# A change to a kernel

A Trainium2 kernel in raw Bass for eight cores. Each change is traced through the code before it is run; then its result is given, and at the end why.

## The inputs

From the reference program:

~~~python
kernel_name = 'mk_seq_postln_d1_jaxref_1024_c6b7c8'
~~~

The reference program's inputs, by name, type and shape, before any split over the cores:

~~~text
L0_attn_x: float32 [8, 2048, 1024]
L0_attn_Wq: float32 [1024, 1024]
L0_attn_bq: float32 [1024]
L0_attn_Wk: float32 [1024, 1024]
L0_attn_bk: float32 [1024]
L0_attn_Wv: float32 [1024, 1024]
L0_attn_bv: float32 [1024]
L0_attn_Wo: float32 [1024, 1024]
L0_attn_bo: float32 [1024]
L0_attn_Wrf: float32 [1, 16, 64, 64]
L0_ffn_base_W: float32 [1024, 1024]
L0_ffn_base_b: float32 [1024]
L0_ffn_disc_mu: float32 [8, 1024]
L0_ffn_disc_sigma: float32 [8, 1024]
L0_ffn_down_W: float32 [8, 1024, 64]
L0_ffn_down_b: float32 [8, 64]
L0_ffn_up_W: float32 [8, 64, 1024]
L0_ffn_up_b: float32 [8, 1024]
L0_ffn_conv_W: float32 [8, 1024, 1024]
L0_ffn_conv_b: float32 [8, 1024]
~~~

## The kernel

This version passes the check below.

~~~python
from contextlib import ExitStack
import numpy as np
import concourse.bass as bass
import concourse.mybir as mybir
from concourse.bass_utils import run_bass_kernel_spmd
F32 = mybir.dt.float32
BF16 = mybir.dt.bfloat16
AF = mybir.ActivationFunctionType
ALU = mybir.AluOpType
AX = mybir.AxisListType
NCORES = 8
L = 2048
D = 1024
C = 8
LT = 16
E = 8
EPS_ATTN = 1e-6
EPS_LN = 1e-5
W3_H = 0
W3_MSEL = 2048
W3_WD = 3072
W3_WU = 3584
W3_CB = 4104
W3_BB = 3072
Y_MSTAT = 3072
Y_MCOLS = 3312
Y_LTERM = 3328
Y_DISC = 3456
Y_MTMP = 3648
S_TOK = 1
S_FT = 10
S_DEN = 11
S_WO = 20
S_ADD = 21
S_RS = 22
S_AP = 23
S_X2T = 24
NSTEP = S_X2T + 31
NST = 9
HELD = (9, 11, 10)
LAST = [9, 11, 10, 0, 1, 12, 2, 3, 13, 4, 5, 14, 6, 7, 15, 8]
PART = (3, 7, 11, 14, 15)
BSTEP = [32, 34, 36, 38, 40, 42, 44, 46, 48, 50, 52, 53]
def build_program():
    nc = bass.Bass("TRN2", target_bir_lowering=False)
    def din(name, shape, dt=F32):
        return nc.dram_tensor(name, shape, dt, kind="ExternalInput").ap()
    xT = din("xT", [128, C * L])
    xtok = din("xtok", [L, D])
    xtok_t = xtok.rearrange("(t p) d -> p t d", p=128)
    wq = din("wq", [128, C * D])
    wk = din("wk", [128, C * D])
    wv = din("wv", [128, C * D])
    wo = din("wo", [128, C * D])
    wbase = din("wbase", [128, C * D])
    w0pair = din("w0pair", [128, C * 128])
    downw = din("downw", [E * 128, C * 64])
    wuaug = din("wuaug", [E * 128, C * 65])
    wct = [din(f"wct{i}", [E * 128, 2 * D]) for i in range(4)]
    smalls = din("smalls", [128, 152])
    rows3 = din("rows3", [1, 3 * D])
    convb = din("convb", [E, D])
    identb = din("identb", [128, 128])
    negmask = din("negmask", [128, 128])
    onesf = din("onesf", [128, 128], F32)
    pidx = din("pidx", [128, 1], F32)
    eidx = din("eidx", [128, 8], F32)
    blk1 = din("blk1", [128, 128], F32)
    indhl = din("indhl", [32, C * 128])
    out = nc.dram_tensor("out", [L, D], F32, kind="ExternalOutput").ap()
    out_t = out.rearrange("(t p) d -> t p d", p=128)
    with ExitStack() as ctx:
        def sb(name, shape, dt=BF16):
            return ctx.enter_context(nc.sbuf_tensor(name, shape, dt))
        def pst(name):
            return ctx.enter_context(nc.psum_tensor(name, [128, 512], F32))
        xt = sb("xt", [128, 16384])
        xr = sb("xr", [128, 16384])
        ekr = sb("ekr", [128, 16384])
        w1 = sb("w1", [128, 8192])
        w2 = sb("w2", [128, 8192])
        w3 = sb("w3", [128, 8192])
        w4 = sb("w4", [128, 8192])
        yt = sb("yt", [128, 8192])
        gt = sb("gt", [128, 8192])
        kring = sb("kring", [128, 3072])
        nring = sb("nring", [128, 1024])
        w0pb = sb("w0pb", [128, C * 128])
        smallsb = sb("smallsb", [128, 152], F32)
        identb_s = sb("identb_s", [128, 128])
        negmask_s = sb("negmask_s", [128, 128])
        onesf_s = sb("onesf_s", [128, 128], F32)
        blk1_s = sb("blk1_s", [128, 128], F32)
        pidx_s = sb("pidx_s", [128, 1], F32)
        eidx_s = sb("eidx_s", [128, 8], F32)
        dcol = sb("dcol", [128, 24], F32)
        dbf = sb("dbf", [128, 16])
        dprow = sb("dprow", [1, 128])
        mx = sb("mx", [128, 128], F32)
        mxhl = sb("mxhl", [128, 256])
        lsum = sb("lsum", [128, 16], F32)
        pick = sb("pick", [128, 32], F32)
        rowidx = sb("rowidx", [128, 1], mybir.dt.uint32)
        expidx = sb("expidx", [128, 1], mybir.dt.uint32)
        bdcol = sb("bdcol", [64, 1], F32)
        lnst = sb("lnst", [128, 80], F32)
        epscol = sb("epscol", [128, 1], F32)
        acc = gt.bitcast(F32)[:, 0:1024]
        acct = [gt.bitcast(F32)[:, 1024 + i * 128:1152 + i * 128] for i in range(2)]
        zst = [yt.bitcast(F32)[:, i * 1024:(i + 1) * 1024] for i in range(3)]
        mstat = yt.bitcast(F32)[:, Y_MSTAT:Y_MSTAT + 240]
        mcols = yt.bitcast(F32)[:, Y_MCOLS:Y_MCOLS + 16]
        lterm = yt.bitcast(F32)[:, Y_LTERM:Y_LTERM + 128]
        discw = yt.bitcast(F32)[:, Y_DISC:Y_DISC + 192]
        mtmp = yt.bitcast(F32)[:, Y_MTMP:Y_MTMP + 64]
        bb = w3.bitcast(F32)[64:65, W3_BB:W3_BB + 1024]
        zf = [w2.bitcast(F32)[:, i * 1024:(i + 1) * 1024] for i in range(4)]
        zf += [w4.bitcast(F32)[:, i * 1024:(i + 1) * 1024] for i in range(4)]
        zf += [ekr.bitcast(F32)[:, i * 1024:(i + 1) * 1024] for i in range(NST - 8)]
        wc = ekr[:, 8192:16384]
        pb = [pst(f"pb{i}") for i in range(8)]
        pbb = [p.bitcast(BF16) for p in pb]
        def sem(name):
            return ctx.enter_context(nc.semaphore(name))
        d_const = sem("d_const")
        d_w0 = sem("d_w0")
        d_ident = sem("d_ident")
        d_wk = [sem(f"d_wk{i}") for i in range(8)]
        d_x0 = [sem(f"d_x0_{i}") for i in range(4)]
        d_xt = [sem(f"d_xt{i}") for i in range(1, 4)]
        d_xr = [sem(f"d_xr{i}") for i in range(4)]
        d_wv = sem("d_wv")
        d_wq = sem("d_wq")
        d_wo = sem("d_wo")
        d_rows = sem("d_rows")
        d_ind = sem("d_ind")
        d_wbase = sem("d_wbase")
        d_bb = sem("d_bb")
        d_wd = sem("d_wd")
        d_wct = [sem(f"d_wct{i}") for i in range(4)]
        d_wu = sem("d_wu")
        d_cb = sem("d_cb")
        d_out = [sem(f"d_out{i}") for i in range(3)]
        k_mm = sem("k_mm")
        ek_mm = sem("ek_mm")
        y_mm = sem("y_mm")
        dcol_mm = sem("dcol_mm")
        z_mm = sem("z_mm")
        drow_mm = sem("drow_mm")
        n_mm = sem("n_mm")
        g_mm = sem("g_mm")
        q_mm = sem("q_mm")
        s_mm = sem("s_mm")
        mxt_mm = sem("mxt_mm")
        st_mm = sem("st_mm")
        den_mm = sem("den_mm")
        wo_mm = sem("wo_mm")
        x2t_mm = sem("x2t_mm")
        loss_mm = sem("loss_mm")
        m_mm = sem("m_mm")
        base_mm = sem("base_mm")
        h_mm = sem("h_mm")
        out_mm = sem("out_mm")
        k_ev = sem("k_ev")
        ek_ex = sem("ek_ex")
        y_ev = sem("y_ev")
        g_eva = sem("g_eva")
        q_ev = sem("q_ev")
        eq_ex = sem("eq_ex")
        den_ln = sem("den_ln")
        rden = sem("rden")
        lna = sem("lna")
        rsa = sem("rsa")
        x2_ap = sem("x2_ap")
        m_ev = sem("m_ev")
        h_ev = sem("h_ev")
        lnb = sem("lnb")
        rsb = sem("rsb")
        o_ap = sem("o_ap")
        v_eps = sem("v_eps")
        v_nz = sem("v_nz")
        k2_sq = sem("k2_sq")
        acc_r = sem("acc_r")
        acc_a = sem("acc_a")
        d_ch = sem("d_ch")
        drow_ev = sem("drow_ev")
        dblk_ev = sem("dblk_ev")
        nt_ev = sem("nt_ev")
        g_evv = sem("g_evv")
        v_disc = sem("v_disc")
        mx_rd = sem("mx_rd")
        mx_hi = sem("mx_hi")
        mx_lo = sem("mx_lo")
        shf_ev = sem("shf_ev")
        res_ad = sem("res_ad")
        bna = sem("bna")
        aga = sem("aga")
        nma = sem("nma")
        x2t_ev = sem("x2t_ev")
        mst_bn = sem("mst_bn")
        m_ch = sem("m_ch")
        l_ch = sem("l_ch")
        e_ch = sem("e_ch")
        v_idx = sem("v_idx")
        v_bd = sem("v_bd")
        v_cb = sem("v_cb")
        mb_ad = sem("mb_ad")
        st_ad = sem("st_ad")
        z_ad = sem("z_ad")
        bnb = sem("bnb")
        agb = sem("agb")
        nmb = sem("nmb")
        phn = sem("phn")
        g_hone = sem("g_hone")
        def kt(i):
            return kring[:, (i % 3) * 512:(i % 3) * 512 + 512]
        def k2(i):
            return kring[:, 1536 + (i % 3) * 512:2048 + (i % 3) * 512]
        def lnd(i):
            return kring.bitcast(F32)[:, (i % 2) * 512:(i % 2) * 512 + 512]
        def rd(i):
            return kring[:, 2048 + (i % 2) * 512:2560 + (i % 2) * 512]
        def shf(ltb):
            return nring[0:32, (ltb % 2) * 512:(ltb % 2) * 512 + 512]
        def qt(i):
            return ekr[:, (i % 12) * 512:(i % 12) * 512 + 512]
        def phi(i):
            return ekr[:, 6144 + (i % 18) * 512:6656 + (i % 18) * 512]
        def dblk(c):
            return ekr[:, 15360 + c * 128:15488 + c * 128]
        def w0(c):
            return w0pb[:, c * 128:c * 128 + 128]
        def x2t(lt, kc):
            b = (lt // 4) * 4096 + kc * 512 + (lt % 4) * 128
            return xt[:, b:b + 128]
        def mxpart(ltb, part):
            m = mxhl[:, (ltb % 2) * 128:(ltb % 2) * 128 + 128]
            return m.rearrange("p (j x) -> p j x", j=4)[:, :, part * 16:part * 16 + 16]
        def ek4(i):
            ltb, c = divmod(i, 8)
            e = ekr[:, ltb * 4096:ltb * 4096 + 4096].rearrange("p (j f) -> p j f", j=4)
            return e[:, :, c * 128:c * 128 + 128]
        def lns(lt):
            return lnst[:, (lt % 4) * 20:(lt % 4) * 20 + 20]
        blk = ctx.enter_context(nc.Block())
        @blk.tensor
        def _(t):
            for i in range(33):
                if i < 32:
                    ltb, c = divmod(i, 8)
                    if i >= 2:
                        t.wait_ge(k_ev, i - 1)
                    if i < 8:
                        t.wait_ge(d_wk[i], 16)
                    elif c == 0:
                        t.wait_ge(d_xt[ltb - 1], 16)
                    for kc in range(C):
                        if i == 0 and kc % 2 == 0:
                            t.wait_ge(d_x0[kc // 2], 16)
                        mm = t.matmul(pb[i % 2][:, 0:512],
                                      w1[:, c * 1024 + kc * 128:c * 1024 + kc * 128 + 128],
                                      xt[:, ltb * 4096 + kc * 512:ltb * 4096 + kc * 512 + 512],
                                      start=(kc == 0), stop=(kc == C - 1))
                    mm.then_inc(k_mm, 1)
                if i >= 1:
                    n = i - 1
                    if n == 0:
                        t.wait_ge(d_w0, 32)
                    t.wait_ge(k2_sq, n + 1)
                    if n >= 2:
                        t.wait_ge(ek_ex, n - 1)
                    for j in range(4):
                        o = pb[2 + n % 2][:, j * 128:j * 128 + 128]
                        t.matmul(o, kt(n)[:, j * 128:j * 128 + 128], w0(n % 8), start=True,
                                 stop=False)
                        mm = t.matmul(o, k2(n)[:, j * 128:j * 128 + 128], negmask_s[:],
                                      start=False, stop=True)
                    mm.then_inc(ek_mm, 1)
            t.wait_ge(ek_ex, 32)
            for g in range(16):
                half, kc = divmod(g, 8)
                if g >= 4:
                    t.wait_ge(y_ev, g - 3)
                for lt in range(LT):
                    if g == 0 and lt % 4 == 0:
                        t.wait_ge(d_xr[lt // 4], 16)
                    mm = t.matmul(pb[g % 4][:, 0:512],
                                  xr[:, lt * 1024 + kc * 128:lt * 1024 + kc * 128 + 128],
                                  ekr[:, lt * 1024 + half * 512:lt * 1024 + half * 512 + 512],
                                  start=(lt == 0), stop=(lt == LT - 1))
                mm.then_inc(y_mm, 1)
                if g == 1:
                    t.wait_ge(acc_a, 24)
                    t.wait_ge(d_const, 80)
                    for c in range(C):
                        mm = t.matmul(pb[4][:, c:c + 1], acc[:, c * 128:c * 128 + 128],
                                      onesf_s[:, 0:1], start=True, stop=True)
                    mm.then_inc(dcol_mm, 1)
                if g == 3:
                    t.wait_ge(d_ch, 1)
                    t.matmul(pb[5][:, 0:8], blk1_s[:], dcol[:, 0:8], start=True,
                             stop=True).then_inc(z_mm, 1)
                if g == 5:
                    t.wait_ge(d_ch, 5)
                    t.wait_ge(d_ident, 16)
                    for c in range(C):
                        t.matmul(pb[6 + c // 4][0:1, (c % 4) * 128:(c % 4) * 128 + 128],
                                 dbf[:, c:c + 1], identb_s[:], start=True, stop=True)
                    t.matmul(pb[4][0:1, 128:256], dbf[:, 8:9], identb_s[:], start=True,
                             stop=True).then_inc(drow_mm, 1)
            t.wait_ge(d_wv, 16)
            t.wait_ge(d_wo, 16)
            t.wait_ge(d_rows, 16)
            t.wait_ge(drow_ev, 1)
            t.wait_ge(y_ev, 16)
            for s in range(C + 1):
                if s < C:
                    if s >= 2:
                        t.wait_ge(nt_ev, s - 1)
                    for kc in range(C):
                        b = kc * 1024 + s * 128
                        t.matmul(pb[s % 2][:, 0:128], w3[:, b:b + 128], yt[:, b:b + 128],
                                 start=(kc == 0), stop=False)
                    t.matmul(pb[s % 2][:, 0:128], kring[0:1, s * 128:s * 128 + 128],
                             kring[0:1, 2048 + s * 128:2176 + s * 128],
                             start=False, stop=True).then_inc(n_mm, 1)
                if s >= 1:
                    c = s - 1
                    t.wait_ge(nt_ev, c + 1)
                    for half in range(2):
                        if c >= 2:
                            t.wait_ge((g_eva, g_evv)[half], c - 1)
                        o = pb[2 + 2 * (c % 2) + half][:, 0:512]
                        mm = t.matmul(o, nring[:, c * 128:c * 128 + 128],
                                      w4[:, c * 1024 + half * 512:c * 1024 + half * 512 + 512],
                                      start=True, stop=(c > 0))
                        if c == 0:
                            mm = t.matmul(o, dprow[:],
                                          kring[0:1, 1024 + half * 512:1536 + half * 512],
                                          start=False, stop=True)
                        mm.then_inc(g_mm, 1)
            def base(lt, oh, bank, alone):
                for kc in range(C):
                    wb = kc * 1024 + oh * 512
                    mm = t.matmul(bank[:, 0:512], x2t(lt, kc), w1[:, wb:wb + 512],
                                  start=(kc == 0), stop=(alone and kc == C - 1))
                return mm
            def base_aside(lt, oh, bank):
                t.wait_ge(x2t_ev, lt + 1)
                base(lt, oh, bank, True).then_inc(base_mm, 1)
            for g in range(NSTEP):
                n = g
                if n < 32:
                    ltb, c = divmod(n, 8)
                    if n == 0:
                        t.wait_ge(d_wq, 16)
                        t.wait_ge(nt_ev, 8)
                    if n >= 2:
                        t.wait_ge(q_ev, n - 1)
                    for kc in range(C):
                        wb = kc * 1024 + c * 128
                        xb = ltb * 4096 + kc * 512
                        mm = t.matmul(pb[n % 2][:, 0:512], w2[:, wb:wb + 128],
                                      xt[:, xb:xb + 512], start=(kc == 0), stop=(kc == C - 1))
                    mm.then_inc(q_mm, 1)
                n = g - S_TOK
                if 0 <= n < 32:
                    t.wait_ge(q_ev, n + 1)
                    if n == 0:
                        t.wait_ge(g_eva, 8)
                        t.wait_ge(g_evv, 8)
                    if n >= 1:
                        t.wait_ge(mx_rd, n)
                    for j in range(4):
                        mm = t.matmul(pb[2][:, j * 128:j * 128 + 128],
                                      qt(n)[:, j * 128:j * 128 + 128], w0(n % 8), start=True,
                                      stop=True)
                    mm.then_inc(s_mm, 1)
                n = g - S_WO
                if 0 <= n < 32:
                    lt, half = divmod(n, 2)
                    if n % 8 == 0:
                        t.wait_ge(phn, n + 8)
                    if n >= 2:
                        t.wait_ge(res_ad, n - 1)
                    for c in range(C):
                        mm = t.matmul(pb[5 + half][:, 0:512],
                                      phi((lt // 4) * 8 + c)[:, (lt % 4) * 128:
                                                             (lt % 4) * 128 + 128],
                                      gt[:, c * 1024 + half * 512:c * 1024 + half * 512 + 512],
                                      start=(c == 0), stop=(c == C - 1))
                    mm.then_inc(wo_mm, 1)
                if g in BSTEP:
                    i = BSTEP.index(g)
                    if i == 0:
                        t.wait_ge(d_wbase, 16)
                        t.wait_ge(q_ev, 32)
                    if i >= 2:
                        t.wait_ge(st_ad, i - 1)
                    base_aside(i // 2, i % 2, pb[i % 2])
                if g % 8 == 1 and 9 <= g <= 33:
                    ltb = (g - 9) // 8
                    t.wait_ge(mx_lo, ltb + 1)
                    if g > S_X2T:
                        t.wait_ge(x2t_ev, (g - S_X2T - 1) // 2 + 1)
                    for j in range(4):
                        b = (ltb % 2) * 128 + j * 32
                        mm = t.transpose(pbb[7][0:32, j * 128:j * 128 + 128], mxhl[:, b:b + 32],
                                         identb_s[:])
                    mm.then_inc(mxt_mm, 1)
                n = g - S_DEN
                if 0 <= n < 32:
                    if n == 0:
                        t.wait_ge(dblk_ev, 1)
                    t.wait_ge(eq_ex, n + 1)
                    if n >= 1:
                        t.wait_ge(den_ln, n)
                    t.matmul(pb[4][:, 0:512], dblk(n % 8), phi(n), start=True,
                             stop=True).then_inc(den_mm, 1)
                n = g - S_FT
                if 0 <= n < 32:
                    ltb, c = divmod(n, 8)
                    if n == 0:
                        t.wait_ge(d_ind, 16)
                    if c == 0:
                        t.wait_ge(shf_ev, ltb + 1)
                    if n >= 1:
                        t.wait_ge(eq_ex, n)
                    t.matmul(pb[3][:, 0:512], w0(c), qt(n), start=True, stop=False)
                    t.matmul(pb[3][:, 0:512], w3[0:32, c * 128:c * 128 + 128], shf(ltb),
                             start=False, stop=True).then_inc(st_mm, 1)
                if g >= S_X2T and (g - S_X2T) % 2 == 0:
                    lt = (g - S_X2T) // 2
                    t.wait_ge(x2_ap, lt + 1)
                    if lt >= 1:
                        t.wait_ge(x2t_ev, lt)
                    t.wait_ge(shf_ev, min(4, (g - 1) // 8))
                    for c in range(C):
                        mm = t.transpose(pbb[7][:, c * 128:c * 128 + 128],
                                         xr[:, lt * 1024 + c * 128:lt * 1024 + c * 128 + 128],
                                         identb_s[:])
                    mm.then_inc(x2t_mm, 1)
            t.wait_ge(mx_rd, 32)
            t.wait_ge(eq_ex, 32)
            base_aside(6, 0, pb[2])
            base_aside(6, 1, pb[3])
            t.wait_ge(den_ln, 32)
            base_aside(7, 0, pb[4])
            t.wait_ge(res_ad, 32)
            t.wait_ge(l_ch, 4)
            t.matmul(pb[6][:, 0:8], onesf_s[:], lsum[:, 0:8], start=True,
                     stop=True).then_inc(loss_mm, 1)
            base_aside(7, 1, pb[5])
            t.wait_ge(st_ad, 14)
            base_aside(8, 0, pb[2])
            base_aside(8, 1, pb[3])
            t.wait_ge(d_wd, 16)
            t.wait_ge(e_ch, 2)
            t.wait_ge(x2t_ev, 16)
            for ltb in range(4):
                if ltb >= 2:
                    t.wait_ge(h_ev, ltb - 1)
                for kc in range(C):
                    mm = t.matmul(pb[6 + ltb % 2][0:64, 0:512],
                                  w3[:, W3_WD + kc * 64:W3_WD + kc * 64 + 64],
                                  xt[:, ltb * 4096 + kc * 512:ltb * 4096 + kc * 512 + 512],
                                  start=(kc == 0), stop=(kc == C - 1))
                mm.then_inc(h_mm, 1)
            for i, n_st in ((0, 12), (2, 16), (1, 18)):
                t.wait_ge(st_ad, n_st)
                for oh in range(2):
                    base(HELD[i], oh, pb[2 * i + oh], False)
            t.wait_ge(d_wu, 16)
            t.wait_ge(h_ev, 4)
            for kc in range(C):
                if kc % 2 == 0:
                    t.wait_ge(d_wct[kc // 2], 16)
                for oh in range(2):
                    mm = t.matmul(pb[6 + oh][0:65, 0:512],
                                  w3[:, W3_WU + kc * 65:W3_WU + kc * 65 + 65],
                                  wc[:, kc * 1024 + oh * 512:kc * 1024 + oh * 512 + 512],
                                  start=(kc == 0), stop=(kc == C - 1))
            mm.then_inc(m_mm, 1)
            for i, lt in enumerate(LAST):
                if i >= 4:
                    t.wait_ge(o_ap, i - 3)
                for oh in range(2):
                    bank = pb[2 * (i % 4) + oh]
                    if lt >= NST:
                        if lt not in HELD:
                            base(lt, oh, bank, False)
                        t.matmul(bank[:, 0:512], identb_s[:],
                                 xr[:, lt * 1024 + oh * 512:lt * 1024 + oh * 512 + 512],
                                 start=False, stop=False)
                    if i == 0 and oh == 0:
                        t.wait_ge(m_ev, 1)
                        t.wait_ge(mb_ad, 1)
                        t.wait_ge(g_hone, 1)
                    mm = t.matmul(bank[:, 0:512], w3[0:65, W3_H + lt * 128:W3_H + lt * 128 + 128],
                                  w3[0:65, W3_MSEL + oh * 512:W3_MSEL + oh * 512 + 512],
                                  start=(lt < NST), stop=True)
                mm.then_inc(out_mm, 1)
        @blk.scalar
        def _(a):
            a.preload_act_table_set("natural_log_exp_and_others")
            a.wait_ge(d_const, 80)
            for i in range(33):
                if i < 32:
                    a.wait_ge(k_mm, i + 1)
                    if i >= 3:
                        a.wait_ge(ek_mm, i - 2)
                    a.activation(kt(i), pb[i % 2][:, 0:512], AF.Identity,
                                 bias=smallsb[:, 8 + i % 8:9 + i % 8], scale=1.0).then_inc(k_ev, 1)
                if i >= 1:
                    n = i - 1
                    a.wait_ge(ek_mm, n + 1)
                    a.activation(ek4(n), pb[2 + n % 2][:].rearrange("p (j f) -> p j f", j=4),
                                 AF.Exp, bias=0.0, scale=1.0).then_inc(ek_ex, 1)
            for g in range(16):
                half, kc = divmod(g, 8)
                a.wait_ge(y_mm, g + 1)
                a.activation(yt[:, kc * 1024 + half * 512:kc * 1024 + half * 512 + 512],
                             pb[g % 4][:, 0:512], AF.Identity, bias=0.0,
                             scale=1.0).then_inc(y_ev, 1)
            for c in range(C):
                a.wait_ge(g_mm, 2 * c + 1)
                a.activation(gt[:, c * 1024:c * 1024 + 512], pb[2 + 2 * (c % 2)][:, 0:512],
                             AF.Identity, bias=0.0, scale=1.0).then_inc(g_eva, 1)
            a.wait_ge(v_eps, 1)
            for g in range(NSTEP):
                lt, odd = divmod(g - S_AP, 2)
                if 0 <= lt < LT and odd == 0:
                    ls = lns(lt)
                    a.wait_ge(nma, lt + 1)
                    a.activation(xr[:, lt * 1024:lt * 1024 + 512], zst[lt % 3][:, 0:512],
                                 AF.Identity, bias=ls[:, 16:17], scale=ls[:, 15:16])
                    a.activation(xr[:, lt * 1024 + 512:lt * 1024 + 1024],
                                 zst[lt % 3][:, 512:1024], AF.Identity, bias=ls[:, 16:17],
                                 scale=ls[:, 15:16]).then_inc(x2_ap, 1)
                n = g
                if n < 32:
                    a.wait_ge(q_mm, n + 1)
                    if n >= 12:
                        a.wait_ge(st_mm, n - 11)
                    a.activation(qt(n), pb[n % 2][:, 0:512], AF.Identity,
                                 bias=smallsb[:, n % 8:n % 8 + 1], scale=1.0).then_inc(q_ev, 1)
                n = g - S_DEN
                if 0 <= n < 32:
                    a.wait_ge(den_mm, n + 1)
                    a.activation(lnd(n), pb[4][:, 0:512], AF.Ln, bias=0.0,
                                 scale=1.0).then_inc(den_ln, 1)
                    a.wait_ge(den_ln, n + 1)
                    if n >= 2:
                        a.wait_ge(phn, n - 1)
                    a.activation(rd(n), lnd(n), AF.Exp, bias=0.0, scale=-1.0).then_inc(rden, 1)
                lt, odd = divmod(g - S_RS, 2)
                if 0 <= lt < LT and odd == 0:
                    ls = lns(lt)
                    a.wait_ge(aga, lt + 1)
                    a.activation(ls[:, 14:15], ls[:, 13:14], AF.Ln, bias=epscol[:],
                                 scale=1.0).then_inc(lna, 1)
                    a.wait_ge(lna, lt + 1)
                    a.activation(ls[:, 15:16], ls[:, 14:15], AF.Exp, bias=0.0,
                                 scale=-0.5).then_inc(rsa, 1)
                n = g - S_FT
                if 0 <= n < 32:
                    a.wait_ge(st_mm, n + 1)
                    if n >= 18:
                        a.wait_ge(wo_mm, (n - 18) // 8 * 8 + 8)
                    a.activation(phi(n), pb[3][:, 0:512], AF.Exp, bias=0.0,
                                 scale=1.0).then_inc(eq_ex, 1)
            a.wait_ge(v_bd, 3)
            for ltb in range(4):
                a.wait_ge(h_mm, ltb + 1)
                a.activation(w3[0:64, W3_H + ltb * 512:W3_H + ltb * 512 + 512],
                             pb[6 + ltb % 2][0:64, 0:512], AF.Relu, bias=bdcol[:],
                             scale=1.0).then_inc(h_ev, 1)
            a.wait_ge(m_mm, 1)
            a.activation(w3[0:64, W3_MSEL:W3_MSEL + 512], pb[6][0:64, 0:512], AF.Identity,
                         bias=0.0, scale=1.0)
            a.activation(w3[0:64, W3_MSEL + 512:W3_MSEL + 1024], pb[7][0:64, 0:512],
                         AF.Identity, bias=0.0, scale=1.0).then_inc(m_ev, 1)
            for i, lt in enumerate(LAST):
                ls = lns(i)
                a.wait_ge(agb, i + 1)
                a.activation(ls[:, 14:15], ls[:, 13:14], AF.Ln, bias=epscol[:],
                             scale=1.0).then_inc(lnb, 1)
                a.wait_ge(lnb, i + 1)
                a.activation(ls[:, 15:16], ls[:, 14:15], AF.Exp, bias=0.0,
                             scale=-0.5).then_inc(rsb, 1)
                a.wait_ge(nmb, i + 1)
                if i >= 3:
                    a.wait_ge(d_out[i % 3], 16 * (i // 3))
                for oh in range(2):
                    x = a.activation(zst[i % 3][:, oh * 512:oh * 512 + 512],
                                     pb[2 * (i % 4) + oh][:, 0:512], AF.Identity,
                                     bias=ls[:, 16:17], scale=ls[:, 15:16])
                x.then_inc(o_ap, 1)
        @blk.vector
        def _(v):
            v.memset(epscol[:], EPS_LN).then_inc(v_eps, 1)
            v.memset(nring[:], 0.0).then_inc(v_nz, 1)
            for i in range(33):
                if i < 32:
                    v.wait_ge(k_ev, i + 1)
                    if i >= 3:
                        v.wait_ge(ek_mm, i - 2)
                    v.tensor_mul(k2(i), kt(i), kt(i)).then_inc(k2_sq, 1)
                if i >= 1:
                    n = i - 1
                    c = n % 8
                    a_c = acc[:, c * 128:c * 128 + 128]
                    v.wait_ge(ek_ex, n + 1)
                    if n < 8:
                        v.tensor_reduce(a_c, ek4(n).rearrange("p j f -> p f j"), AX.X,
                                        ALU.add).then_inc(acc_r, 1)
                    else:
                        v.tensor_reduce(acct[n % 2], ek4(n).rearrange("p j f -> p f j"), AX.X,
                                        ALU.add).then_inc(acc_r, 1)
                        v.wait_ge(acc_r, n + 1)
                        if n >= 16:
                            v.wait_ge(acc_a, n - 15)
                        v.tensor_add(a_c, a_c, acct[n % 2]).then_inc(acc_a, 1)
            v.wait_ge(dcol_mm, 1)
            v.tensor_copy(dcol[:, 0:8], pb[4][:, 0:8]).then_inc(d_ch, 1)
            v.wait_ge(z_mm, 1)
            v.reciprocal(dcol[:, 8:16], pb[5][:, 0:8]).then_inc(d_ch, 1)
            v.wait_ge(d_ch, 2)
            v.tensor_mul(dcol[:, 16:24], dcol[:, 0:8], dcol[:, 8:16]).then_inc(d_ch, 1)
            v.wait_ge(d_ch, 3)
            v.tensor_scalar(dcol[:, 16:24], dcol[:, 16:24], EPS_ATTN, None,
                            ALU.add).then_inc(d_ch, 1)
            v.wait_ge(d_ch, 4)
            v.tensor_copy(dbf[:, 0:8], dcol[:, 0:8])
            v.tensor_copy(dbf[:, 8:16], dcol[:, 16:24]).then_inc(d_ch, 1)
            v.wait_ge(drow_mm, 1)
            v.tensor_copy(kring[0:1, 2048:2560], pb[6][0:1, 0:512])
            v.tensor_copy(kring[0:1, 2560:3072], pb[7][0:1, 0:512])
            v.tensor_scalar(dprow[:], pb[4][0:1, 128:256], 0.5, None,
                            ALU.mult).then_inc(drow_ev, 1)
            v.wait_ge(y_mm, 16)
            for c in range(C):
                x = v.tensor_scalar(dblk(c), blk1_s[:], dcol[:, 16 + c:17 + c], None, ALU.mult)
            x.then_inc(dblk_ev, 1)
            for s in range(C + 1):
                if s < C:
                    c = s
                    if c == 0:
                        v.wait_ge(v_nz, 1)
                    v.wait_ge(n_mm, c + 1)
                    v.tensor_scalar(nring[0:64, c * 128:c * 128 + 64], pb[c % 2][0:64, 0:64],
                                    dcol[0:64, 8 + c:9 + c], None, ALU.mult)
                    v.tensor_scalar(nring[64:128, c * 128 + 64:c * 128 + 128],
                                    pb[c % 2][64:128, 64:128], dcol[64:128, 8 + c:9 + c], None,
                                    ALU.mult).then_inc(nt_ev, 1)
                if s >= 1:
                    c = s - 1
                    v.wait_ge(g_mm, 2 * c + 2)
                    v.tensor_copy(gt[:, c * 1024 + 512:c * 1024 + 1024],
                                  pb[3 + 2 * (c % 2)][:, 0:512]).then_inc(g_evv, 1)
            v.wait_ge(d_const, 80)
            iv3 = discw.rearrange("p (c k e) -> p c k e", c=C, k=3)
            mu3 = smallsb[:, 16:80].rearrange("p (c e) -> p c e", c=C)
            sg3 = smallsb[:, 80:144].rearrange("p (c e) -> p c e", c=C)
            mi3 = mtmp.rearrange("p (c e) -> p c e", c=C)
            v.tensor_mul(iv3[:, :, 0, :], sg3, sg3).then_inc(v_disc, 1)
            v.wait_ge(v_disc, 1)
            v.reciprocal(iv3[:, :, 0, :], iv3[:, :, 0, :]).then_inc(v_disc, 1)
            v.wait_ge(v_disc, 2)
            v.tensor_mul(mi3, mu3, iv3[:, :, 0, :]).then_inc(v_disc, 1)
            v.wait_ge(v_disc, 3)
            v.tensor_mul(iv3[:, :, 2, :], mu3, mi3).then_inc(v_disc, 1)
            v.tensor_scalar(iv3[:, :, 1, :], mi3, -2.0 / 1024.0, None, ALU.mult)
            v.wait_ge(v_disc, 4)
            v.tensor_scalar(iv3[:, :, 0, :], iv3[:, :, 0, :], 1.0 / 1024.0, None, ALU.mult)
            v.tensor_reduce(lsum[:, 8:16], iv3[:, :, 2, :].rearrange("p c e -> p e c"), AX.X,
                            ALU.add).then_inc(v_disc, 1)
            v.wait_ge(v_disc, 5)
            v.tensor_scalar(lsum[:, 8:16], lsum[:, 8:16], 1.0 / 1024.0, None,
                            ALU.mult).then_inc(v_disc, 1)
            def half_aside(i, b):
                lt, oh = divmod(i, 2)
                v.wait_ge(base_mm, i + 1)
                v.tensor_add(zf[lt][:, oh * 512:oh * 512 + 512], pb[b][:, 0:512],
                             xr[:, lt * 1024 + oh * 512:lt * 1024 + oh * 512 + 512]
                             ).then_inc(st_ad, 1)
            pending = []
            for g in range(NSTEP):
                lt, odd = divmod(g - S_AP, 2)
                if 0 <= lt < LT and odd == 0:
                    ls = lns(lt)
                    v.wait_ge(rsa, lt + 1)
                    v.scalar_tensor_tensor(ls[:, 16:17], ls[:, 12:13], -1.0, ls[:, 15:16],
                                           ALU.mult, ALU.mult).then_inc(nma, 1)
                n = g - S_ADD
                if 0 <= n < 32:
                    lt, half = divmod(n, 2)
                    z = zst[lt % 3][:, half * 512:half * 512 + 512]
                    ls = lns(lt)
                    v.wait_ge(wo_mm, n + 1)
                    if lt >= 3:
                        v.wait_ge(x2_ap, lt - 2)
                    v.tensor_add(z, pb[5 + half][:, 0:512],
                                 xr[:, lt * 1024 + half * 512:lt * 1024 + half * 512 + 512]
                                 ).then_inc(res_ad, 1)
                    v.wait_ge(res_ad, n + 1)
                    v.bn_stats(ls[:, half * 6:half * 6 + 6], z).then_inc(bna, 1)
                    if half == 1:
                        v.wait_ge(bna, n + 1)
                        v.bn_aggr(ls[:, 12:14], ls[:, 0:12]).then_inc(aga, 1)
                n = g - S_TOK
                if 0 <= n < 32:
                    ltb, c = divmod(n, 8)
                    m = mx[:, (ltb % 2) * 64:(ltb % 2) * 64 + 64]
                    m4 = m.rearrange("p (j c h) -> p j c h", j=4, c=C)
                    v.wait_ge(s_mm, n + 1)
                    v.tensor_reduce(m4[:, :, c, :],
                                    pb[2][:].rearrange("p (j h f) -> p j h f", j=4, h=2), AX.X,
                                    ALU.max, negate=True).then_inc(mx_rd, 1)
                    if c == 7:
                        m3 = m.rearrange("p (j x) -> p j x", j=4)
                        v.wait_ge(mx_rd, n + 1)
                        if ltb >= 2:
                            v.wait_ge(mxt_mm, ltb - 1)
                        v.tensor_copy(mxpart(ltb, 0), m3).then_inc(mx_hi, 1)
                        v.wait_ge(mx_hi, ltb + 1)
                        v.tensor_sub(mxpart(ltb, 1), m3, mxpart(ltb, 0)).then_inc(mx_lo, 1)
                if g % 8 == 1 and 9 <= g <= 33:
                    ltb = (g - 9) // 8
                    v.wait_ge(mxt_mm, ltb + 1)
                    v.tensor_copy(shf(ltb), pbb[7][0:32, 0:512]).then_inc(shf_ev, 1)
                lt, odd = divmod(g - S_X2T, 2)
                if 0 <= lt < LT and odd == 0:
                    v.wait_ge(x2t_mm, lt + 1)
                    v.tensor_copy(
                        xt[:, (lt // 4) * 4096:(lt // 4) * 4096 + 4096].rearrange(
                            "p (c l) -> p c l", c=C)[:, :, (lt % 4) * 128:(lt % 4) * 128 + 128],
                        pbb[7][:].rearrange("p (c l) -> p c l", c=C)).then_inc(x2t_ev, 1)
                    if lt in PART:
                        pending.extend((c, PART.index(lt)) for c in range(C))
                n = len(pending) if g == NSTEP - 1 else 4 if g >= NSTEP - 3 else 1
                for c, q in pending[:n]:
                    lo = PART[q - 1] + 1 if q else 0
                    b = (lo // 4) * 4096 + c * 512 + (lo % 4) * 128
                    v.wait_ge(x2t_ev, PART[q] + 1)
                    v.bn_stats(mstat[:, c * 30 + q * 6:c * 30 + q * 6 + 6],
                               xt[:, b:b + (PART[q] + 1 - lo) * 128]).then_inc(mst_bn, 1)
                del pending[:n]
                if g - 1 in BSTEP:
                    half_aside(BSTEP.index(g - 1), BSTEP.index(g - 1) % 2)
            v.wait_ge(mst_bn, 40)
            for c in range(C):
                x = v.bn_aggr(mcols[:, c * 2:c * 2 + 2], mstat[:, c * 30:c * 30 + 30])
            x.then_inc(m_ch, 1)
            m3 = mcols.rearrange("p (c k) -> p c k", c=C)
            v.wait_ge(m_ch, 1)
            v.tensor_mul(mtmp[:, 0:8], m3[:, :, 0], m3[:, :, 0]).then_inc(m_ch, 1)
            v.wait_ge(m_ch, 2)
            v.tensor_add(m3[:, :, 1], m3[:, :, 1], mtmp[:, 0:8]).then_inc(m_ch, 1)
            lt4 = lterm.rearrange("p (k c e) -> p k c e", k=2, c=C)
            v.wait_ge(m_ch, 3)
            v.tensor_mul(lt4[:, 0], iv3[:, :, 0, :], m3[:, :, 1:2].to_broadcast([128, C, 8]))
            v.tensor_mul(lt4[:, 1], iv3[:, :, 1, :],
                         m3[:, :, 0:1].to_broadcast([128, C, 8])).then_inc(l_ch, 2)
            v.wait_ge(l_ch, 2)
            v.tensor_reduce(lsum[:, 0:8], lterm.rearrange("p (k e) -> p e k", e=8), AX.X,
                            ALU.add).then_inc(l_ch, 1)
            v.wait_ge(l_ch, 3)
            v.tensor_add(lsum[:, 0:8], lsum[:, 0:8], lsum[:, 8:16]).then_inc(l_ch, 1)
            half_aside(12, 2)
            half_aside(13, 3)
            v.wait_ge(loss_mm, 1)
            v.tensor_reduce(pick[:, 0:1], pb[6][:, 0:8], AX.X, ALU.min).then_inc(e_ch, 1)
            v.wait_ge(e_ch, 1)
            v.tensor_scalar(pick[:, 8:16], pb[6][:, 0:8], pick[:, 0:1], None,
                            ALU.is_equal).then_inc(e_ch, 1)
            v.wait_ge(e_ch, 2)
            v.scalar_tensor_tensor(pick[:, 16:24], pick[:, 8:16], -8.0, eidx_s[:], ALU.mult,
                                   ALU.add).then_inc(e_ch, 1)
            v.wait_ge(e_ch, 3)
            v.tensor_reduce(pick[:, 24:25], pick[:, 16:24], AX.X, ALU.min).then_inc(e_ch, 1)
            v.wait_ge(e_ch, 4)
            v.tensor_scalar(rowidx[:], pick[:, 24:25], 128.0, pidx_s[:], ALU.mult, ALU.add)
            v.tensor_copy(expidx[:], pick[:, 24:25]).then_inc(v_idx, 1)
            v.tensor_scalar(pick[0:64, 0:8], pick[0:64, 16:24], pick[0:64, 24:25], None,
                            ALU.is_equal).then_inc(v_bd, 1)
            v.wait_ge(v_bd, 1)
            v.tensor_mul(pick[0:64, 8:16], smallsb[0:64, 144:152],
                         pick[0:64, 0:8]).then_inc(v_bd, 1)
            v.wait_ge(v_bd, 2)
            v.tensor_reduce(bdcol[:], pick[0:64, 8:16], AX.X, ALU.add).then_inc(v_bd, 1)
            for i, b in ((14, 4), (15, 5), (16, 2), (17, 3)):
                half_aside(i, b)
            v.wait_ge(d_cb, 16)
            v.wait_ge(d_bb, 16)
            v.tensor_add(bb, bb, w3[64:65, W3_CB:W3_CB + 1024]).then_inc(v_cb, 1)
            v.wait_ge(m_mm, 1)
            v.wait_ge(v_cb, 1)
            v.tensor_add(w3[64:65, W3_MSEL:W3_MSEL + 512], pb[6][64:65, 0:512],
                         bb[:, 0:512])
            v.tensor_add(w3[64:65, W3_MSEL + 512:W3_MSEL + 1024], pb[7][64:65, 0:512],
                         bb[:, 512:1024]).then_inc(mb_ad, 1)
            z_done = 0
            for i, lt in enumerate(LAST):
                ls = lns(i)
                b0 = pb[2 * (i % 4)]
                b1 = pb[2 * (i % 4) + 1]
                v.wait_ge(out_mm, i + 1)
                if lt < NST:
                    v.tensor_add(b0[:, 0:512], b0[:, 0:512], zf[lt][:, 0:512])
                    v.tensor_add(b1[:, 0:512], b1[:, 0:512], zf[lt][:, 512:1024]).then_inc(z_ad, 1)
                    z_done += 1
                    v.wait_ge(z_ad, z_done)
                if i >= 4:
                    v.wait_ge(o_ap, i - 3)
                v.bn_stats(ls[:, 0:6], b0[:, 0:512])
                v.bn_stats(ls[:, 6:12], b1[:, 0:512]).then_inc(bnb, 1)
                v.wait_ge(bnb, i + 1)
                v.bn_aggr(ls[:, 12:14], ls[:, 0:12]).then_inc(agb, 1)
                v.wait_ge(rsb, i + 1)
                v.scalar_tensor_tensor(ls[:, 16:17], ls[:, 12:13], -1.0, ls[:, 15:16],
                                       ALU.mult, ALU.mult).then_inc(nmb, 1)
        @blk.sync
        def _(sp):
            for dst, ext in ((smallsb, smalls), (onesf_s, onesf), (blk1_s, blk1),
                             (pidx_s, pidx), (eidx_s, eidx)):
                sp.dma_start(dst[:], ext).then_inc(d_const, 16)
            sp.wait_ge(n_mm, 8)
            sp.dma_start(bb, rows3[0:1, 2048:3072]).then_inc(d_bb, 16)
            for i, lt in enumerate(LAST):
                sp.wait_ge(o_ap, i + 1)
                sp.dma_start(out_t[lt], zst[i % 3]).then_inc(d_out[i % 3], 16)
            sp.wait_ge(d_out[0], 16 * 6)
            sp.wait_ge(d_out[1], 16 * 5)
            sp.wait_ge(d_out[2], 16 * 5)
        @blk.gpsimd
        def _(g):
            g.dma_start(w1[:, 0:1024], wk[:, 0:1024]).then_inc(d_wk[0], 16)
            for i in range(4):
                g.dma_start(xt[:, i * 1024:(i + 1) * 1024], xT[:, i * 1024:(i + 1) * 1024]
                            ).then_inc(d_x0[i], 16)
            g.dma_start(w0pb[:], w0pair).then_inc(d_w0, 16)
            g.dma_start(negmask_s[:], negmask).then_inc(d_w0, 16)
            for i in range(1, 8):
                g.dma_start(w1[:, i * 1024:(i + 1) * 1024], wk[:, i * 1024:(i + 1) * 1024]
                            ).then_inc(d_wk[i], 16)
            for i in range(1, 4):
                g.dma_start(xt[:, i * 4096:(i + 1) * 4096], xT[:, i * 4096:(i + 1) * 4096]
                            ).then_inc(d_xt[i - 1], 16)
            g.dma_start(identb_s[:], identb).then_inc(d_ident, 16)
            for i in range(4):
                g.dma_start(xr[:, i * 4096:(i + 1) * 4096].rearrange("p (t d) -> p t d", t=4),
                            xtok_t[:, i * 4:(i + 1) * 4, :]).then_inc(d_xr[i], 16)
            g.dma_start(w3[:], wv).then_inc(d_wv, 16)
            g.dma_start(w4[:], wo).then_inc(d_wo, 16)
            g.dma_start(w2[:], wq).then_inc(d_wq, 16)
            g.wait_ge(ek_mm, 32)
            g.dma_start(kring[0:1, 0:2048], rows3[0:1, 0:2048]).then_inc(d_rows, 16)
            g.dma_start(w1[:], wbase).then_inc(d_wbase, 16)
            g.wait_ge(n_mm, 8)
            g.dma_start(w3[0:32, 0:1024], indhl).then_inc(d_ind, 16)
            g.memset(w3[64:65, W3_H:W3_H + 2048], 1.0).then_inc(g_hone, 1)
            g.wait_ge(g_hone, 1)
            for n in range(32):
                g.wait_ge(rden, n + 1)
                g.tensor_mul(phi(n), phi(n), rd(n)).then_inc(phn, 1)
            by_row = bass.IndirectOffsetOnAxis(ap=rowidx[:, 0:1], axis=0)
            g.wait_ge(wo_mm, 32)
            g.wait_ge(v_idx, 1)
            g.indirect_dma_start(w3[:, W3_WD:W3_WD + 512], None, downw, by_row
                                 ).then_inc(d_wd, 16)
            g.indirect_dma_start(w3[:, W3_WU:W3_WU + 520], None, wuaug, by_row
                                 ).then_inc(d_wu, 16)
            for i in range(4):
                g.indirect_dma_start(wc[:, i * 2048:(i + 1) * 2048], None, wct[i],
                                     by_row).then_inc(d_wct[i], 16)
            g.indirect_dma_start(w3[:, W3_CB:W3_CB + 1024], None, convb,
                                 bass.IndirectOffsetOnAxis(ap=expidx[:, 0:1], axis=0)
                                 ).then_inc(d_cb, 16)
    return nc
def _chunkT(wT):
    m = wT.shape[1]
    return np.ascontiguousarray(
        wT.reshape(8, 128, m).transpose(1, 0, 2).reshape(128, 8 * m))
def prep_inputs(inp):
    f32 = np.float32
    Wq = np.asarray(inp["L0_attn_Wq"], f32)
    Wk = np.asarray(inp["L0_attn_Wk"], f32)
    Wv = np.asarray(inp["L0_attn_Wv"], f32)
    Wo = np.asarray(inp["L0_attn_Wo"], f32)
    Wrf = np.asarray(inp["L0_attn_Wrf"], f32)
    baseW = np.asarray(inp["L0_ffn_base_W"], f32)
    x = np.asarray(inp["L0_attn_x"], f32)
    shared = {}
    shared["wq"] = _chunkT(Wq.T)
    shared["wk"] = np.ascontiguousarray(
        Wk.T.reshape(8, 128, 8, 128).transpose(1, 2, 0, 3).reshape(128, 8192))
    shared["wv"] = _chunkT(Wv.T)
    shared["wo"] = _chunkT(Wo.T)
    shared["wbase"] = _chunkT(baseW.T)
    W0 = Wrf[0]
    blk = np.zeros((8, 128, 128), f32)
    for c in range(8):
        blk[c, 0:64, 0:64] = W0[2 * c]
        blk[c, 64:128, 64:128] = W0[2 * c + 1]
    shared["w0pair"] = np.ascontiguousarray(
        blk.transpose(1, 0, 2).reshape(128, 1024))
    downW = np.asarray(inp["L0_ffn_down_W"], f32)
    shared["downw"] = np.ascontiguousarray(
        downW.reshape(8, 8, 128, 64).transpose(0, 2, 1, 3).reshape(1024, 512))
    upW = np.asarray(inp["L0_ffn_up_W"], f32)
    upb = np.asarray(inp["L0_ffn_up_b"], f32)
    aug = np.concatenate([upW.transpose(0, 2, 1),
                          upb[:, :, None]], axis=2)
    shared["wuaug"] = np.ascontiguousarray(
        aug.reshape(8, 8, 128, 65).transpose(0, 2, 1, 3).reshape(1024, 520))
    convW = np.asarray(inp["L0_ffn_conv_W"], f32)
    wct = (convW.transpose(0, 2, 1).reshape(8, 8, 128, 1024)
           .transpose(0, 2, 1, 3).reshape(1024, 8192))
    for i in range(4):
        shared[f"wct{i}"] = np.ascontiguousarray(wct[:, i * 2048:(i + 1) * 2048])
    bq = np.asarray(inp["L0_attn_bq"], f32)
    bk = np.asarray(inp["L0_attn_bk"], f32)
    mu = np.asarray(inp["L0_ffn_disc_mu"], f32)
    sg = np.asarray(inp["L0_ffn_disc_sigma"], f32)
    bd = np.asarray(inp["L0_ffn_down_b"], f32)
    smalls = np.zeros((128, 152), f32)
    smalls[:, 0:8] = bq.reshape(8, 128).T
    smalls[:, 8:16] = bk.reshape(8, 128).T
    smalls[:, 16:80] = mu.T.reshape(8, 128, 8).transpose(1, 0, 2).reshape(128, 64)
    smalls[:, 80:144] = sg.T.reshape(8, 128, 8).transpose(1, 0, 2).reshape(128, 64)
    smalls[0:64, 144:152] = bd.T
    shared["smalls"] = smalls
    bv = np.asarray(inp["L0_attn_bv"], f32)
    bo = np.asarray(inp["L0_attn_bo"], f32)
    bb = np.asarray(inp["L0_ffn_base_b"], f32)
    shared["rows3"] = np.concatenate([bv, bo, bb])[None, :].astype(f32)
    shared["convb"] = np.asarray(inp["L0_ffn_conv_b"], f32)
    shared["identb"] = np.eye(128, dtype=f32)
    nm = np.zeros((128, 128), f32)
    nm[0:64, 0:64] = -0.5
    nm[64:128, 64:128] = -0.5
    shared["negmask"] = nm
    shared["onesf"] = np.ones((128, 128), f32)
    shared["pidx"] = np.arange(128, dtype=f32).reshape(128, 1)
    shared["eidx"] = np.tile(np.arange(8, 16, dtype=f32), (128, 1))
    b1 = np.zeros((128, 128), f32)
    b1[0:64, 0:64] = 1.0
    b1[64:128, 64:128] = 1.0
    shared["blk1"] = b1
    ind = np.zeros((32, 8, 128), f32)
    for c in range(8):
        for h in range(2):
            ind[2 * c + h, c, h * 64:h * 64 + 64] = 1.0
            ind[16 + 2 * c + h, c, h * 64:h * 64 + 64] = 1.0
    shared["indhl"] = ind.reshape(32, 1024)
    in_maps = []
    for b in range(NCORES):
        m = dict(shared)
        m["xT"] = np.ascontiguousarray(
            x[b].T.reshape(8, 128, 4, 512).transpose(1, 2, 0, 3).reshape(128, 16384))
        m["xtok"] = np.ascontiguousarray(x[b])
        in_maps.append(m)
    return in_maps
def kernel(**inputs):
    in_maps = prep_inputs(inputs)
    nc = build_program()
    res = run_bass_kernel_spmd(nc, in_maps, core_ids=list(range(NCORES)))
    return np.stack([np.asarray(r["out"], np.float32) for r in res.results], axis=0)
~~~

## The check

Each version is built for the chip and then run in the instruction-level simulator with its race detector on. The run must end, and the outputs must be finite and agree with the reference within bounds. A version can fail by a data race, a semaphore race, a deadlock, NaN or inf, wrong values, a read of memory that it has not written, or a refusal by the build. The simulator fills memory that was never written with NaN and refuses most reads of bytes that still belong to an earlier tile.

## Change 1, to the kernel above

~~~diff
--- before.py
+++ after.py
@@ -113,6 +113,7 @@
         lterm = yt.bitcast(F32)[:, Y_LTERM:Y_LTERM + 128]
         discw = yt.bitcast(F32)[:, Y_DISC:Y_DISC + 192]
         mtmp = yt.bitcast(F32)[:, Y_MTMP:Y_MTMP + 64]
+        junk = w3[:, W3_WD:W3_WD + 1024]
         bb = w3.bitcast(F32)[64:65, W3_BB:W3_BB + 1024]
         zf = [w2.bitcast(F32)[:, i * 1024:(i + 1) * 1024] for i in range(4)]
         zf += [w4.bitcast(F32)[:, i * 1024:(i + 1) * 1024] for i in range(4)]
@@ -177,6 +178,7 @@
         lnb = sem("lnb")
         rsb = sem("rsb")
         o_ap = sem("o_ap")
+        mst_ac = sem("mst_ac")
         v_eps = sem("v_eps")
         v_nz = sem("v_nz")
         k2_sq = sem("k2_sq")
@@ -197,7 +199,6 @@
         aga = sem("aga")
         nma = sem("nma")
         x2t_ev = sem("x2t_ev")
-        mst_bn = sem("mst_bn")
         m_ch = sem("m_ch")
         l_ch = sem("l_ch")
         e_ch = sem("e_ch")
@@ -527,6 +528,18 @@
                 a.activation(gt[:, c * 1024:c * 1024 + 512], pb[2 + 2 * (c % 2)][:, 0:512],
                              AF.Identity, bias=0.0, scale=1.0).then_inc(g_eva, 1)
             a.wait_ge(v_eps, 1)
+            def moment(m, c, k, q):
+                lo = PART[q - 1] + 1 if q else 0
+                b = (lo // 4) * 4096 + c * 512 + (lo % 4) * 128
+                n = (PART[q] + 1 - lo) * 128
+                a.wait_ge(x2t_ev, PART[q] + 1)
+                if m >= 2:
+                    a.wait_ge(mst_ac, m - 1)
+                a.activation(junk[:, (m % 2) * 512:(m % 2) * 512 + n], xt[:, b:b + n], (AF.Identity, AF.Square)[k], bias=0.0,
+                             scale=1.0, accum_out=mstat[:, c * 10 + k * 5 + q:c * 10 + k * 5 + q + 1]
+                             ).then_inc(mst_ac, 1)
+            pending = []
+            n_mom = 0
             for g in range(NSTEP):
                 lt, odd = divmod(g - S_AP, 2)
                 if 0 <= lt < LT and odd == 0:
@@ -569,6 +582,16 @@
                         a.wait_ge(wo_mm, (n - 18) // 8 * 8 + 8)
                     a.activation(phi(n), pb[3][:, 0:512], AF.Exp, bias=0.0,
                                  scale=1.0).then_inc(eq_ex, 1)
+                lt, odd = divmod(g - S_X2T - 1, 2)
+                if 0 <= lt and odd == 0 and lt in PART:
+                    pending.extend((c, k, PART.index(lt)) for c in range(C) for k in range(2))
+                for c, k, q in pending[:2 if g < 46 else 3]:
+                    moment(n_mom, c, k, q)
+                    n_mom += 1
+                del pending[:2 if g < 46 else 3]
+            for c, k, q in pending:
+                moment(n_mom, c, k, q)
+                n_mom += 1
             a.wait_ge(v_bd, 3)
             for ltb in range(4):
                 a.wait_ge(h_mm, ltb + 1)
@@ -684,7 +707,6 @@
                 v.tensor_add(zf[lt][:, oh * 512:oh * 512 + 512], pb[b][:, 0:512],
                              xr[:, lt * 1024 + oh * 512:lt * 1024 + oh * 512 + 512]
                              ).then_inc(st_ad, 1)
-            pending = []
             for g in range(NSTEP):
                 lt, odd = divmod(g - S_AP, 2)
                 if 0 <= lt < LT and odd == 0:
@@ -736,27 +758,14 @@
                         xt[:, (lt // 4) * 4096:(lt // 4) * 4096 + 4096].rearrange(
                             "p (c l) -> p c l", c=C)[:, :, (lt % 4) * 128:(lt % 4) * 128 + 128],
                         pbb[7][:].rearrange("p (c l) -> p c l", c=C)).then_inc(x2t_ev, 1)
-                    if lt in PART:
-                        pending.extend((c, PART.index(lt)) for c in range(C))
-                n = len(pending) if g == NSTEP - 1 else 4 if g >= NSTEP - 3 else 1
-                for c, q in pending[:n]:
-                    lo = PART[q - 1] + 1 if q else 0
-                    b = (lo // 4) * 4096 + c * 512 + (lo % 4) * 128
-                    v.wait_ge(x2t_ev, PART[q] + 1)
-                    v.bn_stats(mstat[:, c * 30 + q * 6:c * 30 + q * 6 + 6],
-                               xt[:, b:b + (PART[q] + 1 - lo) * 128]).then_inc(mst_bn, 1)
-                del pending[:n]
                 if g - 1 in BSTEP:
                     half_aside(BSTEP.index(g - 1), BSTEP.index(g - 1) % 2)
-            v.wait_ge(mst_bn, 40)
-            for c in range(C):
-                x = v.bn_aggr(mcols[:, c * 2:c * 2 + 2], mstat[:, c * 30:c * 30 + 30])
-            x.then_inc(m_ch, 1)
+            v.wait_ge(mst_ac, 80)
+            v.tensor_reduce(mcols, mstat[:, 0:80].rearrange("p (x q) -> p x q", q=5), AX.X,
+                            ALU.add).then_inc(m_ch, 1)
             m3 = mcols.rearrange("p (c k) -> p c k", c=C)
             v.wait_ge(m_ch, 1)
-            v.tensor_mul(mtmp[:, 0:8], m3[:, :, 0], m3[:, :, 0]).then_inc(m_ch, 1)
-            v.wait_ge(m_ch, 2)
-            v.tensor_add(m3[:, :, 1], m3[:, :, 1], mtmp[:, 0:8]).then_inc(m_ch, 1)
+            v.tensor_scalar(mcols, mcols, 1.0 / 2048.0, None, ALU.mult).then_inc(m_ch, 2)
             lt4 = lterm.rearrange("p (k c e) -> p k c e", k=2, c=C)
             v.wait_ge(m_ch, 3)
             v.tensor_mul(lt4[:, 0], iv3[:, :, 0, :], m3[:, :, 1:2].to_broadcast([128, C, 8]))
~~~

### Trace

1. Hunks in order.
 - New `junk = w3[:, W3_WD:W3_WD + 1024]`: bf16 columns 3072 to 4095 of w3, all partitions.
 - Semaphore `mst_ac` added and `mst_bn` removed.
 - Scalar queue: a function `moment(m, c, k, q)`, a list `pending` and a counter `n_mom` before the step loop.
 - Scalar queue: at the end of each step, an append on `divmod(g - S_X2T - 1, 2)`, then two or three moments; after the loop, the rest of `pending`.
 - Vector queue: `pending` and the `bn_stats` block removed, with their `x2t_ev` waits and `mst_bn` increments.
 - Vector queue: `wait_ge(mst_bn, 40)` and the `bn_aggr` calls become `wait_ge(mst_ac, 80)`, a `tensor_reduce` of `mstat[:, 0:80]` and a scaling by 1/2048 that increments `m_ch` by 2.

2. junk bytes, early side. Could the scratch overwrite Wv while it is still read? w3 is read as Wv by the matmuls that increment `n_mm`. The scalar queue has waited for `g_mm` up to 15 before its step loop, and the g_mm matmul for c = 7 follows all eight n_mm groups on the tensor queue. The Trainium skill's TensorE page states that MATMULs start and complete in program order. The first moment runs much later still, so nothing reads Wv then. indhl occupies w3[0:32, 0:1024] and the ones row ends at column 2048; bb is fp32 3072 to 4095, which is bf16 6144 to 8191. None of these meets 3072 to 4095.

3. junk bytes, late side. The indirect loads fill W3_WD at 3072 to 3583 and W3_WU at 3584 to 4103, which overlap the scratch. They are issued after `g.wait_ge(v_idx, 1)`. The `v_idx` increment comes after `v.wait_ge(mst_ac, 80)` on the vector queue, through m_ch, l_ch, loss_mm and e_ch. If 80 is the number of all moments, every scratch write precedes those loads.

4. junk slots. Sizes from PART = (3, 7, 11, 14, 15): token-tile counts 4, 4, 4, 3, 1, so n is 512, 512, 512, 384, 128. The slot `(m % 2) * 512` holds each. For m = 2 the wait is `mst_ac >= 1`, so moment 0 is complete; for m = 63 it is 62, so moments 0 to 61 are complete. Reuse of a slot is ordered.

5. Sources. For q = 3, lo = 12, b = 3*4096 + c*512 + 0 and 384 columns end inside chunk c of block 3. For q = 4, lo = 15, b = 3*4096 + c*512 + 384 with 128 columns. Each read waits for `x2t_ev >= PART[q] + 1`, which the vector copy into xt increments. After that xt is only read, so moving the read to the scalar engine keeps its ordering.

6. mstat. Columns c*10 + k*5 + q run from 0 to 79, inside the 240 columns at fp32 3072 of yt, beyond the third zst slot that ends at 3072. The operands of `accum_out` are [128, 1] fp32 in SBUF. The ScalarE pages describe an accumulator output, and immediate scale and bias. Whether Square sits in the preloaded set is not listed by name; the table-set page calls cheap functions filler, and that pages' list is partial, so this point stays minor.

7. Cross-queue waits inside the step loop. Could a moment wait on something that needs a later scalar step? The first append is lt = 3, at g = 24 + 1 + 6 = 31. It waits for `x2t_ev >= 4`, incremented by vector step 30. That vector step waits for `x2t_mm >= 4` from tensor step 30, which needs `x2_ap >= 4` from scalar step 23 + 6 = 29. Tensor step 30 also needs `eq_ex >= 20`, from scalar step 29, and `den_ln >= 19`, from scalar step 29. All are earlier than 31, so this wait is met. A middle trip, lt = 11, has g = 47 with the vector copy at step 46; same distance.

8. Now the count. The wait is for 80 = 8 chunks * 2 moments * 5 parts, so all five members of PART must be appended. The append condition is `lt, odd = divmod(g - S_X2T - 1, 2)` with `odd == 0 and lt in PART`, so lt is appended at g = 25 + 2*lt:
 - lt = 3 at 31,
 - lt = 7 at 39,
 - lt = 11 at 47,
 - lt = 14 at 53,
 - lt = 15 at 55.
 NSTEP = S_X2T + 31 = 24 + 31 = 55, and `range(NSTEP)` ends at g = 54. Is there a trip at 55? No. At g = 54 the divmod of 29 by 2 gives lt = 14, odd = 1, which appends nothing.

9. Does something else add the last part? The loop after the steps, `for c, k, q in pending: moment(n_mom, c, k, q)`, only drains what is already in the list. Simulated by hand: 16 entries at 31, two a step, gone after 38. Sixteen at 39, two a step through 45 and the remaining two at 46. Sixteen at 47, three a step, gone at 52. Sixteen at 53, three at 53 and three at 54, leaving 10 for the final loop. The total is 4 * 16 = 64 moments. The vector copy itself does reach lt = 15, at g = 24 + 30 = 54, so the removed code handled this part at its own step 54; the scalar version is one step later and falls off the end.

10. Consequence. `mst_ac` has no other increment, so it stops at 64. The vector queue stands at `v.wait_ge(mst_ac, 80)`. Its later `l_ch` increments never happen, so the tensor queue stands at `t.wait_ge(l_ch, 4)` before the loss matmul. The scalar queue stands at `a.wait_ge(v_bd, 3)`, which only the vector queue increments, and gpsimd at `v_idx`. The sync queue waits on `o_ap`. No queue can advance.

11. Remaining places. The scaling's `.then_inc(m_ch, 2)` raises m_ch from 1 to 3, matching `wait_ge(m_ch, 3)`; the reduce gives 16 outputs in the order c, k, matching `m3[:, :, 0]` and `[:, :, 1]`, the mean and the mean square. Columns c*10 + k*5 + 4 would be written by no moment at the reduce, but the wait of 80 is never passed, so no read of them takes place.

12. Ranking. The shortfall of 16 increments follows from constants and holds on every schedule. The scratch overlap with the expert weights is closed by the `v_idx` chain, and the possible table question is small. The forecast is that the kernel stops with the vector queue waiting for 80 at 64.

Verdict before the run: it deadlocks (chance of passing: 2 in 100).

### Result

The version deadlocked.

~~~text
DeadlockException: Deadlock detected!
simulate(): machine quiescent with 5 timeline(s) still parked — deadlock:
  Core 0: DVE is stuck at I-4300 (EventSemaphore, just before kernel.py:764): mst_ac (Sem175) is 64 and must be >= 80. Everything found on this core that adds to it has run; ACT I-3494 (Activation, kernel.py:538) is the last in program order.
  Core 0: SP is stuck at I-4506 (EventSemaphore, just before kernel.py:841): o_ap (Sem174) is 0 and must be >= 1. ACT I-3513 (Activation, kernel.py:618) would add 1, but comes 18 instructions after I-3495, where ACT is stuck; 15 more instructions would add to it.
  Core 0: PE is stuck at I-2398 (EventSemaphore, just before kernel.py:452): l_ch (Sem197) is 0 and must be >= 4. DVE I-4306 (TensorTensor, kernel.py:772) would add 2, but comes 6 instructions after I-4300, where DVE is stuck; 2 more instructions would add to it.
  Core 0: PL is stuck at I-4640 (EventSemaphore, just before kernel.py:879): v_idx (Sem199) is 0 and must be >= 1. DVE I-4325 (TensorCopy, kernel.py:793) would add 1, but comes 25 instructions after I-4300, where DVE is stuck.
  Core 0: ACT is stuck at I-3495 (EventSemaphore, just before kernel.py:598): v_bd (Sem200) is 0 and must be >= 3. DVE I-4326 (TensorScalarPtr, kernel.py:794) would add 1, but comes 26 instructions after I-4300, where DVE is stuck; 2 more instructions would add to it.
~~~

## Trying a fix

Step 8 already found the fault: part 15 of `PART` would be appended only at g = 55, outside `range(NSTEP)`. The message's `mst_ac` at 64 against 80 on DVE is its missing 16 moments. A repair can queue them before the final drain, leaving earlier steps untouched.

~~~diff
--- before.py
+++ after.py
@@ -590,4 +590,5 @@
                     n_mom += 1
                 del pending[:2 if g < 46 else 3]
+            pending.extend((c, k, len(PART) - 1) for c in range(C) for k in range(2))
             for c, k, q in pending:
                 moment(n_mom, c, k, q)
~~~

The drain now runs 10 + 16 = 26 moments, so `mst_ac` ends at 80 and all 80 `mstat` columns are written. Their wait for `x2t_ev` at 16 is met by vector step 54, which needs nothing later from the scalar queue. The scratch writes still precede `v_idx`. The new risk is code the deadlock hid: the reduce, the scaling that raises `m_ch` by 2, and the expert choice resting on the accumulated sums. Chance of passing: 90 in 100.

The patched version passed the check.

The run confirms that with the 16 added moments every queue finishes and that the outputs agree with the reference in the simulator; the patched version was not run on a chip. The patch cures the fault: it supplies the missing sums and leaves the wait for 80 as it was. It takes nothing out of the change, and the printed code shows no other place with the same slip.

## Why change 1 failed

The rule comes from the code: a wait for at least a count is met only if the increments that can run without first passing that wait add up to the count. Before the change the vector queue appended each part in the step of its own copy, and emptied the list at `NSTEP - 1`. A chip would hang too (not run); the Trainium skill's page on debugging hangs lists unsatisfiable semaphore waits as a cause.

The trace in hindsight. The verdict before the run was right, and by the real cause. Steps 8, 9 and 10 decided it, and they hold: the step at which the last part would be queued, the count that the hand drain gives, and the five parked queues.

The doubt in step 6, whether Square sits in the preloaded table set, is not settled by the deadlock. The patched version uses the same activations and passes, so the simulator accepts them; a chip was not run. The scratch overlap in step 3 also stands in the patched version, closed there by the `v_idx` chain now that all 80 moments exist.

To carry over. When work moves to another engine's step loop with an offset in steps, compute the step at which the last item is queued and compare it with the loop's end, then total the increments, those of any drain after the loop included, against the wait.
